# A change to a kernel

A Trainium2 kernel in raw Bass. Each change is traced through the code before it is run; then its result is given, and at the end why.

## The inputs

From the reference program:

~~~python
kernel_name = 'mk_lm_tower_d4_tok_ids512_r4_7ccc0a'
~~~

The reference program's inputs, by name, type and shape:

~~~text
x: int32 [8, 512]
L0_tok_conv_w: float32 [128, 8000, 3]
L0_attn_W_q: float32 [128, 128]
L0_attn_W_k: float32 [128, 128]
L0_attn_W_v: float32 [512, 128]
L0_attn_W_out: float32 [128, 512]
L0_ffn_gfc1_w: float32 [128, 128]
L0_ffn_gfc1_b: float32 [128]
L0_ffn_gfc2_w: float32 [8, 128]
L0_ffn_gfc2_b: float32 [8]
L0_ffn_W1: float32 [512, 128]
L0_ffn_b1: float32 [512]
L0_ffn_W2: float32 [128, 512]
L0_ffn_b2: float32 [128]
L0_ffn_ln_g: float32 [128]
L0_ffn_ln_b: float32 [128]
L0_ffn_tv_W1: float32 [8, 512, 128]
L0_ffn_tv_b1: float32 [8, 512]
L0_ffn_tv_W2: float32 [8, 128, 512]
L0_ffn_tv_b2: float32 [8, 128]
L0_ffn_tv_ln_g: float32 [8, 128]
L0_ffn_tv_ln_b: float32 [8, 128]
L1_attn_W_Q: float32 [128, 128]
L1_attn_W_K: float32 [128, 128]
L1_attn_W_V: float32 [128, 128]
L1_attn_W_G: float32 [128, 128]
L1_attn_W_O: float32 [128, 128]
L1_attn_gn_weight: float32 [128]
L1_attn_gn_bias: float32 [128]
L1_ffn_gate_weight: float32 [1, 128, 8]
L1_ffn_experts: float32 [8, 128, 128]
L2_attn_Wx: float32 [128, 64]
L2_attn_Wt: float32 [128, 64]
L2_attn_bt: float32 [64]
L2_attn_Wa: float32 [64, 1]
L2_attn_ba: float32 [1]
L2_ffn_router_w: float32 [8, 128]
L2_ffn_w_gate: float32 [8, 128, 256]
L2_ffn_w_up: float32 [8, 128, 256]
L2_ffn_w_down: float32 [8, 256, 128]
L3_attn_W: float32 [384, 128]
L3_attn_b: float32 [384]
L3_ffn_gate_w: float32 [64, 128]
L3_ffn_w1: float32 [64, 128, 64]
L3_ffn_w3: float32 [64, 128, 64]
L3_ffn_w2: float32 [64, 64, 128]
L3_ffn_sw1: float32 [128, 128]
L3_ffn_sw3: float32 [128, 128]
L3_ffn_sw2: float32 [128, 128]
~~~

## The kernel

This version passes the check below. Parts that the changes do not touch are left out, as marked.

~~~python
import numpy as np
import concourse.bass as bass
from concourse import mybir
from contextlib import ExitStack
F32 = mybir.dt.float32
I32 = mybir.dt.int32
U32 = mybir.dt.uint32
ALU = mybir.AluOpType
ACT = mybir.ActivationFunctionType
AX = mybir.AxisListType
P = 128
B, T, D = 8, 512, 128
NC_ = T // P
NT = B * NC_
# ... lines 15 to 18 left out
PAIRS = B // 2
# ... lines 20 to 29 left out
    def sb(self, name, shape, dtype=F32):
        return self.enter_context(self.nc.sbuf_tensor(name, shape, dtype))
# ... lines 32 to 36 left out
    def __init__(self, ctx, nc, name, per=0):
        self.sem = ctx.semaphore(name)
# ... lines 39 to 41 left out
def shape_constants():
# ... lines 43 to 48 left out
    out = {
# ... lines 50 to 57 left out
        "ones": np.ones((P, T)),
# ... lines 59 to 64 left out
class Memory:
    def __init__(self, ctx, nc, dram):
        self.ctx, self.nc, self.dram = ctx, nc, dram
        self.h_more = self.sb("h", [P, NT + 2 * NC_, D])
        self.h = self.h_more[:, 0:NT, :]
        self.bank = [ctx.enter_context(nc.psum_tensor(f"bank{n}", [P, T], F32)) for n in range(8)]
# ... lines 71 to 73 left out
    def sb(self, name, shape, dtype=F32):
        return self.ctx.enter_context(self.nc.sbuf_tensor(name, shape, dtype))
# ... lines 76 to 79 left out
    def load(self, layer, name):
        src = self.dram[name]
        self.load_log.append(name)
        t = layer.enter_context(self.nc.sbuf_tensor(f"w_{name}_{len(self.load_log)}", list(src.shape), src.dtype))
        s = layer.semaphore(f"loaded_{name}_{len(self.load_log)}")
# ... lines 85 to 90 left out
    def __init__(self, ctx, nc, m, tag, slots=(0, 1), tiles=NC_):
# ... lines 92 to 134 left out
def conv_attention_and_modulated_ffn(ctx, nc, m):
    S = range(2)
    w = m.w
    sig = lambda name, per=0: Signal(ctx, nc, "la_" + name, per)
# ... lines 139 to 146 left out
    ids = m.sb("ids", [P, NT], I32)
# ... lines 148 to 150 left out
    rows = m.big[:, 0:NT * TAPS * D].rearrange("p (n k) -> p n k", n=NT)
# ... lines 152 to 194 left out
    sig = lambda name, per=0: Signal(ctx, nc, "mf_" + name, per)
# ... lines 196 to 208 left out
    with nc.Block() as block:
        @block.sync
        def _(sp):
            for _, t, s, src in loads + rest + late:
# ... lines 213 to 216 left out
            for _, t, s, src in gate_loads:
# ... lines 218 to 221 left out
            for _, t, s, src in ahead:
# ... lines 223 to 226 left out
            for _, t, s, src in beside:
                sp.dma_start(t, src).then_inc(s, 16)
        @block.gpsimd
        def _(pool):
            pool.dma_start(ids[:, :], m.dram["ids"]).then_inc(ids_in.sem, 16)
            pool.wait_ge(ids_in.sem, 16)
            for n in range(NT):
# ... lines 234 to 255 left out
        def _(dve):
# ... lines 257 to 275 left out
            def totals(i):
                for s in S:
                    dve.wait_ge(k_phi.sem, k_phi.at(i, s + 1))
                    nc.vector.tensor_tensor_scan(EX[s][:, 0, :], w["ones"][:, :], KT(i, s), 0.0, ALU.mult, ALU.add).then_inc(z_sb.sem, 1)
# ... lines 280 to 358 left out
            def inputs(i):
# ... lines 360 to 374 left out
                for s in S:
                    nc.vector.tensor_scalar(gb2[s][:, :], w["ones"][:, 0:P], grow[:, 2 * i + s:2 * i + s + 1], w["gate_row"][:, 1:2],
# ... lines 377 to 403 left out
            for n in ("ones", "causal", "pair_mask", "parity"):
# ... lines 405 to 473 left out
        def _(act):
# ... lines 475 to 557 left out
        def _(pe):
# ... lines 559 to 744 left out
            for name, _, s, _ in loads:
# ... lines 746 to 830 left out
def retention_and_balanced_experts(ctx, nc, m):
    S = range(2)
    sig = lambda name, per: Signal(ctx, nc, "re_" + name, per)
# ... lines 834 to 878 left out
    sig = lambda name, per=0: Signal(ctx, nc, "be_" + name, per)
# ... lines 880 to 888 left out
    sig = lambda name, per=0: Signal(ctx, nc, "ap_" + name, per)
    axt_ps, axt_sb, kq_ps, kq_sb = sig("xt_ps"), sig("xt_sb"), sig("kq_ps"), sig("kq_sb")
    AB = m.bank[2:4]
    o = NT * (D + 1)
# ... lines 893 to 895 left out
    with nc.Block() as block:
        @block.sync
        def _(sp):
            for _, t, sem, src in late + ahead:
                sp.dma_start(t[:, :], src).then_inc(sem, 16)
        @block.gpsimd
        def _(pool):
# ... lines 903 to 927 left out
        def _(dve):
# ... lines 929 to 998 left out
            def selected(h):
# ... lines 1000 to 1005 left out
                link(nc.vector.tensor_tensor_scan(PRE[0:HE, :], w["ones"][0:HE, :], EQ[0:HE, :], 0.0, ALU.mult, ALU.add))
# ... lines 1007 to 1090 left out
            def some(count):
                for _ in range(count):
# ... lines 1093 to 1119 left out
        def _(act):
# ... lines 1121 to 1191 left out
        def _(pe):
# ... lines 1193 to 1308 left out
            def columns(h, k):
# ... lines 1310 to 1314 left out
                nc.tensor.matmul(OB[0][:, 0:NC_ * HE], w["ones"][:, 0:P], G8[h][:, :], start=True, stop=True).then_inc(col_ps.sem, 1)
# ... lines 1316 to 1413 left out
    def __init__(self, ctx, nc, m, tag, rows, E, per=1):
# ... lines 1415 to 1440 left out
def attention_and_experts(ctx, nc, m):
# ... lines 1442 to 1451 left out
    sig = lambda name, per: Signal(ctx, nc, "aa_" + name, per)
    XA = m.big[:, 0:NT * (D + 1)].rearrange("p (n d) -> p n d", d=D + 1)
    o = NT * (D + 1)
# ... lines 1455 to 1476 left out
    sig = lambda name, per: Signal(ctx, nc, "rf_" + name, per)
# ... lines 1478 to 1505 left out
    COUNT = PAIRS * NC_
    norm_c = Norm(ctx, nc, m, "bp", slots=(2, 3))
    sig = lambda name: Signal(ctx, nc, "bp_" + name, 2)
# ... lines 1509 to 1518 left out
    with nc.Block() as block:
        @block.sync
        def _(sp):
            for _, t, sem, src in late + ahead:
# ... lines 1523 to 1532 left out
        def _(pool):
# ... lines 1534 to 1536 left out
            for n in range(COUNT):
                if n == COUNT - 1:
# ... lines 1539 to 1541 left out
        def _(dve):
# ... lines 1543 to 1565 left out
            def chunk_front(step):
                if step == C_STATS:
                    dve.wait_ge(h_sb.sem, h_sb.at(COUNT - NC_, E))
# ... lines 1569 to 1572 left out
                for l in range(B):
                    if step == C_PRODUCTS[l]:
                        if l == 0:
                            dve.wait_ge(bq_sb.sem, 2)
                            dve.wait_ge(bk_sb.sem, 2)
                            dve.wait_ge(used.sem, used.at(COUNT - 1, CS))
# ... lines 1579 to 1581 left out
            def route(j, tile, step):
                logits, e2_at, shares = (LAST_LOGITS, LAST_E2, LAST_SHARES) if j == COUNT - 1 else (LOGITS, E2, SHARES)
# ... lines 1584 to 1659 left out
            for n in range(COUNT):
# ... lines 1661 to 1668 left out
            iteration(COUNT, None, tile_of(COUNT - 1), attention=False)
            for step in range(CS):
                units(COUNT - 1, CS + step)
                chunk_front(CS + step)
            dve.wait_ge(h_sb.sem, h_sb.at(COUNT - 1, E))
        @block.scalar
        def _(act):
# ... lines 1676 to 1678 left out
            def route(j, parity, step):
# ... lines 1680 to 1682 left out
                if step == (LAST_EXP if j == COUNT - 1 else EXP):
# ... lines 1684 to 1744 left out
            for n in range(COUNT):
                iteration(n, n // NC_, n % NC_)
            iteration(COUNT, None, 0, attention=False)
            for step in range(CS):
                units(COUNT - 1, CS + step)
        @block.tensor
        def _(pe):
# ... lines 1752 to 1857 left out
            for n in range(COUNT):
# ... lines 1859 to 1864 left out
            iteration(COUNT, (PAIRS - 1) * 2 * NC_, 0, attention=False)
            for step in range(CS):
                units(COUNT - 1, (COUNT - 1) % 2, CS + step)
def batch_attention(ctx, nc, m):
    S = range(2)
    sig = lambda name, per: Signal(ctx, nc, "ba_" + name, per)
# ... lines 1871 to 1903 left out
    with nc.Block() as block:
        @block.sync
        def _(sp):
            for _, t, s, src in ahead:
                sp.dma_start(t[:, :], src).then_inc(s, 16)
        @block.gpsimd
        def _(pool):
# ... lines 1911 to 1914 left out
        def _(dve):
# ... lines 1916 to 1967 left out
        def _(act):
# ... lines 1969 to 2000 left out
        def _(pe):
# ... lines 2002 to 2015 left out
                for s in S:
                    nc.tensor.matmul(KP[s][:, :], w["b_w"][:, D:2 * D], XT[s][:, :], start=True, stop=True).then_inc(k_ps.sem, 1)
                values(c)
            def values(c):
                for s in S:
                    if c:
                        pe.wait_ge(q_sb.sem, q_sb.at(c - 1, s + 1))
                    for k in range(NC_):
                        nc.tensor.matmul(VP[s][:, k * P:(k + 1) * P], (XT[s] if c else XC[s])[:, k * P:(k + 1) * P], w["b_w"][:, 2 * D:3 * D],
                                         start=k == 0, stop=False, skip_group_check=True)
                    last = nc.tensor.matmul(VP[s][:, :].rearrange("p (l d) -> p l d", d=D), w["first_row"][:, :],
                                            w["b_b"][:, :].rearrange("p (o d) -> p o d", o=1).broadcast_to([P, NC_, D]), start=False, stop=True,
                                            skip_group_check=True)
                    last.then_inc(v_ps.sem, 1)
            for c in range(NC_):
                for half in S:
                    if c:
                        pe.wait_ge(qk.sem, made(c, 4 * half + 4))
                    if c and half == 0:
                        pe.wait_ge(sh_sb.sem, sh_sb.at(c - 1, 1))
                    for b in S:
                        o = 24 - 16 * half - 8 * b
                        for g in range(4):
                            last = nc.tensor.matmul(SP[32 * g:32 * g + 32, :], w["head_win"][:, o:o + 32],
                                                    QK[4 * half + g].rearrange("p (a b t) -> p a b t", b=2, t=P)[:, :, b, :],
                                                    start=half == 0 and b == 0, stop=half == 1 and b == 1)
                    last.then_inc(sc_ps.sem, 1)
                pe.wait_ge(sh_sb.sem, sh_sb.at(c, 1))
                if c:
                    pe.wait_ge(st.sem, st.at(c - 1, 2))
                for a in range(4):
                    last = nc.tensor.transpose(SPT[:, :].rearrange("p (l a y) -> p a l y", l=L, a=4)[:, a, :, :], SH[:, a * P:(a + 1) * P], w["ident"][:, :])
                last.then_inc(sct_ps.sem, 1)
                if c == 0:
                    values(0)
                if c + 1 < NC_:
                    project(c + 1)
                for half in S:
                    pe.wait_ge(pv.sem, pv.at(c, 4 * half + 4))
                    if c:
                        pe.wait_ge(h_sb.sem, h_sb.at(c - 1, half + 1))
                    every = m.big[:, 4 * half * L * D:4 * (half + 1) * L * D].rearrange("p (l m d) -> p l m d", l=4, m=L)
                    for k in range(L):
                        last = nc.tensor.matmul(OUT[half][:, :].rearrange("p (l d) -> p l d", d=D), w["ident"][:, :], every[:, :, k, :],
                                                start=k == 0, stop=k == L - 1)
                    last.then_inc(sum_ps.sem, 1)
            for s in S:
                pe.wait_ge(norm_m.ready.sem, s + 1)
                for k in range(NC_):
                    last = nc.tensor.transpose(TURN[s][:, k * P:(k + 1) * P], MX[s][:, k, :], w["ident"][:, :])
                last.then_inc(mt_ps.sem, 1)
def capacity_mixture(ctx, nc, m):
    S = range(2)
    w = m.w
    named = lambda tag: lambda name, per=0: Signal(ctx, nc, tag + name, per)
    w13 = ctx.sb("w13", [P, CE, 2 * CH])
    w13_in, w2_in = ctx.semaphore("loaded_w13"), ctx.semaphore("loaded_w2")
    w2 = m.big[:, NT * D:NT * D + CE // 2 * 2 * D].rearrange("p (q n) -> p q n", n=2 * D)
    place_of = ctx.sb("place", [P, PAIRS, 4 * NC_])
    share = ctx.sb("share", [P, PAIRS, 4 * NC_])
    idx = ctx.sb("cc_idx", [P, PAIRS, 4 * NC_], I32)
    late = [(n, *m.load(ctx, n)) for n in ("iota", "earlier", "spare", "sw1", "sw3", "sw2")]
    sig = named("cr_")
    R8 = 2 * NC_
    R9 = R8 + 1
    XNA = m.big[:, 0:NT * D].rearrange("p (n d) -> p n d", d=D)
    GX = [m.XT, m.t512a]
    area = [m.KM[s][:, :, :].rearrange("p a t -> p (a t)") for s in S]
    ne = lambda v: v.rearrange("p (n e) -> p n e", e=CE)
    en = lambda v: v.rearrange("p (e n) -> p e n", n=R9)
    SC = [area[0][:, p * T:(p + 1) * T] for p in S]
    OH = [ne(area[0][:, (2 + k) * T:(3 + k) * T]) for k in S]
    M, INCL, KEEP = (area[1][:, n * CE * R9:(n + 1) * CE * R9] for n in range(3))
    v8 = ctx.sb("cr_v8", [P, R8, 8])
    i8 = ctx.sb("cr_i8", [P, R8, 8], U32)
    ids, pos, val, slot, alt, part_of = (ctx.sb("cr_" + n, [P, 2, R8]) for n in ("ids", "pos", "val", "slot", "alt", "part"))
    sidx = ctx.sb("cr_sidx", [P, PAIRS, 2 * R8], I32)
    vsum = ctx.sb("cr_vsum", [P, R8])
    norms = [Norm(ctx, nc, m, f"cr{p}", slots=(2 * p, 2 * p + 1)) for p in S]
    B_STEPS, C_STEPS = 8, 12
    gx_ps, gx_sb, lg_ps, sc_sb = sig("xt_ps", 2), sig("xt_sb", 2), sig("lg_ps", 1), sig("sc_sb", 1)
    bst, cst, cu_sb, pos_ps, idx_sb, kept = sig("bst", B_STEPS), sig("cst", C_STEPS), sig("cu_sb", 1), sig("pos_ps", 1), sig("idx_sb", 1), sig("kept", 1)
    scattered, keep_in = sig("scattered", 0), sig("keep_in", 0)
    nth = lambda i: i // 2 - (i % 2 == 0)
    TB = lambda i, s: m.bank[2 * (i % 2) + s]
    LG, COUNT = (lambda i: m.bank[4 + i % 2]), (lambda i: m.bank[6 + i % 2])
    tiles = lambda i, s: XNA[:, (2 * i + s) * NC_:(2 * i + s + 1) * NC_, :]
    sig = named("cs_")
    SG = [m.t512b[s][:, :] for s in S]
    SHARED_G = lambda i, s: (TB(i, 0), LG(i))[s]
    SHARED_U = lambda i, s: (TB(i, 1), COUNT(i))[s]
    SHARED_Y = SHARED_G
    sg_ps, su_ps, sg_sb, s1_sb, s2_sb, sy_ps, sh_sb = (sig(n, 2) for n in ("g_ps", "u_ps", "g_sb", "s1_sb", "s2_sb", "y_ps", "h_sb"))
    sig = named("ce_")
    UN, SLOTS, DEEP, ROOM = CE // 2, 8, 4, 2
    QC = CAP // P
    X = lambda u: m.KM[0][:, u % SLOTS, :]
    Y = lambda u: m.KM[1][:, u % SLOTS, :]
    XT = lambda u: m.XT[u % 2]
    TH = lambda u: m.t512a[u % 2][:, u // 2 % 2 * CAP:(u // 2 % 2 + 1) * CAP]
    AA = lambda u: m.t512b[u % 2][:, u // 2 % 2 * CAP:(u // 2 % 2 + 1) * CAP]
    x_in = [sig(f"x_in{u}", 16) for u in range(SLOTS)]
    y_out = [sig(f"y_out{u}", 16) for u in range(SLOTS)]
    x_free, xt_ps, xt_sb, gu_ps, th_sb, a_sb = (sig(n) for n in ("x_free", "xt_ps", "xt_sb", "gu_ps", "th_sb", "a_sb"))
    aa_sb, y_ps, y_sb = (sig(n) for n in ("aa_sb", "y_ps", "y_sb"))
    XP = lambda u: m.bank[u % 2]
    GU = lambda u: m.bank[2 + u % DEEP]
    YP = lambda u: m.bank[6 + u % 2]
    acf = lambda v: v.rearrange("p (a c f) -> p a c f", a=2, c=QC)
    rows = lambda t, u: t[u * 2 * CAP:(u + 1) * 2 * CAP, :].rearrange("(a p c) d -> p a (c d)", a=2, c=QC)
    nd = lambda v: v.rearrange("p (a n) -> p a n", a=2)
    sig = named("cc_")
    BACK = [m.KM[b // 2 % 2][:, 4 * (b % 2):4 * (b % 2) + 2, :].rearrange("p k (c d) -> p k c d", c=NC_) for b in range(4)]
    got = [[sig(f"got{b}_{k}") for k in range(2)] for b in range(B)]
    summed, first, stored = sig("summed"), sig("first"), sig("stored")
    with nc.Block() as block:
        @block.sync
        def _(sp):
            for _, t, sem, src in late:
                sp.dma_start(t[:, :], src).then_inc(sem, 16)
            sp.dma_start(w13[:, :, :].rearrange("p e n -> p (e n)"), m.dram["w13"]).then_inc(w13_in, 16)
            sp.dma_start(w2.rearrange("p q n -> p (q n)"), m.dram["w2_pairs"]).then_inc(w2_in, 16)
            sp.wait_ge(scattered.sem, 16 * 2 * NT)
            for u in range(UN):
                if u >= SLOTS:
                    sp.wait_ge(x_free.sem, u - SLOTS + 1)
                sp.dma_start(nd(X(u)), rows(m.queues, u)).then_inc(x_in[u % SLOTS].sem, 16)
            for b in range(B):
                sp.wait_ge(summed.sem, b + 1)
                sp.dma_start(m.out[b, :, :].rearrange("(c p) d -> p c d", p=P), m.h[:, b * NC_:(b + 1) * NC_, :]).then_inc(stored.sem, 16)
            sp.wait_ge(stored.sem, 16 * B)
        @block.gpsimd
        def _(pool):
            def scatter(i):
                if i:
                    pool.wait_ge(norms[i % 2].ready.sem, norms[i % 2].ready.at(nth(i), 2))
                pool.wait_ge(idx_sb.sem, i + 1)
                for s in S:
                    for c in range(NC_):
                        if i == 0 and s == 0 and c == NC_ - 1:
                            root(3)
                        for k in range(2):
                            q = k * R8 + s * NC_ + c
                            pool.indirect_dma_start(
                                out=m.queues, out_offset=bass.IndirectOffsetOnAxis(ap=sidx[:, i, q:q + 1].bitcast(U32), axis=0),
                                in_=tiles(i, s)[:, c, :], in_offset=None).then_inc(scattered.sem, 16)
            root = lambda i: norms[i % 2].gpsimd(pool, nth(i))
            nc.gpsimd.memset(KEEP, 1.0).then_inc(keep_in.sem, 1)
            pool.wait_ge(keep_in.sem, 1)
            nc.gpsimd.memset(en(KEEP)[:, :, 0:1], 0.0).then_inc(keep_in.sem, 1)
            root(1)
            pool.wait_ge(m.queues_zero, 16)
            root(2)
            for i in range(PAIRS):
                scatter(i)
            for u in range(UN):
                pool.wait_ge(y_sb.sem, u + 1)
                pool.dma_start(rows(m.results, u), nd(Y(u))).then_inc(y_out[u % SLOTS].sem, 16)
            for u in range(SLOTS):
                pool.wait_ge(y_out[u].sem, 16 * UN // SLOTS)
            pool.wait_ge(kept.sem, 2 * PAIRS)
            for b in range(B):
                if b >= 4:
                    pool.wait_ge(summed.sem, b - 3)
                for k in range(2):
                    for c in range(NC_):
                        q = k * R8 + b % 2 * NC_ + c
                        pool.indirect_dma_start(
                            out=BACK[b % 4][:, k, c, :], out_offset=None, in_=m.results,
                            in_offset=bass.IndirectOffsetOnAxis(ap=idx[:, b // 2, q:q + 1].bitcast(U32), axis=0)).then_inc(got[b][k].sem, 16)
        @block.vector
        def _(dve):
            def stats(i):
                norms[i % 2].vector_stats(dve, nth(i), norms[i % 2].pair(i))
                norms[i % 2].vector_aggr(dve, nth(i))
            def scale(i):
                norms[i % 2].vector_scale(dve, nth(i), norms[i % 2].pair(i), [tiles(i, s) for s in S])
            def choose(i):
                n = [0]
                def link(ins):
                    n[0] += 1
                    ins.then_inc(bst.sem, 1)
                    dve.wait_ge(bst.sem, bst.at(i, n[0]))
                sc = ne(SC[i % 2])
                over = lambda v: v.rearrange("p (n o) -> p n o", o=1).broadcast_to([P, R8, CE])
                iota = w["iota"][:, :].rearrange("p (o e) -> p o e", o=1).broadcast_to([P, R8, CE])
                dve.wait_ge(sc_sb.sem, i + 1)
                for t in range(R8):
                    last = nc.vector.max(v8[:, t, :], sc[:, t, :])
                link(last)
                for t in range(R8):
                    last = nc.vector.max_index(i8[:, t, :], v8[:, t, :], sc[:, t, :])
                link(last)
                link(nc.vector.tensor_copy(ids[:, :, :].rearrange("p k n -> p n k"), i8[:, :, 0:2]))
                for k in range(2):
                    last = nc.vector.tensor_tensor(OH[k], iota, over(ids[:, k, :]), ALU.is_equal)
                link(last)
                if i:
                    link(nc.vector.tensor_copy(en(M)[:, :, 0], en(INCL)[:, :, R8]))
                else:
                    link(nc.vector.memset(en(M)[:, :, 0], 0.0))
                link(nc.vector.tensor_tensor(en(M)[:, :, 1:R9].rearrange("p e n -> p n e"), OH[0], OH[1], ALU.add))
                nc.vector.tensor_tensor_scan(INCL, KEEP, M, 0.0, ALU.mult, ALU.add).then_inc(cu_sb.sem, 1)
                link(nc.vector.tensor_tensor(vsum[:, :], v8[:, :, 0], v8[:, :, 1], ALU.add))
                link(nc.vector.tensor_scalar(vsum[:, :], vsum[:, :], 1e-20, None, ALU.add))
                assert n[0] == B_STEPS
            def place(i):
                n = [0]
                def link(ins):
                    n[0] += 1
                    ins.then_inc(cst.sem, 1)
                    dve.wait_ge(cst.sem, cst.at(i, n[0]))
                kn = lambda v: v.rearrange("p o (k n) -> p (o k) n", k=2)
                spare = w["spare"][:, i * 2 * R8:(i + 1) * 2 * R8].rearrange("p (k n) -> p k n", k=2)
                dve.wait_ge(pos_ps.sem, i + 1)
                count = ne(COUNT(i)[:, :])
                for k in range(2):
                    link(nc.vector.tensor_tensor(OH[k], OH[k], count, ALU.mult))
                for k in range(2):
                    link(nc.vector.tensor_reduce(pos[:, k, :], OH[k], AX.X, ALU.add))
                link(nc.vector.scalar_tensor_tensor(slot[:, :, :], ids[:, :, :], float(CAP), pos[:, :, :], ALU.mult, ALU.add))
                link(nc.vector.tensor_scalar(val[:, :, :], pos[:, :, :], float(CAP), None, ALU.is_lt))
                link(nc.vector.tensor_tensor(alt[:, :, :], slot[:, :, :], spare, ALU.subtract))
                link(nc.vector.tensor_tensor(alt[:, :, :], alt[:, :, :], val[:, :, :], ALU.mult))
# ... lines 2240 to 2310 left out
            last_part(UN - 1)
            dve.wait_ge(sh_sb.sem, sh_sb.at(PAIRS - 1, 2))
            for b in range(B):
                routed_sum(b)
        @block.scalar
        def _(act):
            def scores(i):
                for s in S if i else ():
                    act.wait_ge(gx_ps.sem, gx_ps.at(i - 1, s + 1))
                    if i >= 2:
                        act.wait_ge(su_ps.sem, su_ps.at(i - 2, s + 1))
                    nc.scalar.copy(GX[i % 2][s][:, :], TB(i, s)[:, :]).then_inc(gx_sb.sem, 1)
                act.wait_ge(lg_ps.sem, i + 1)
                if i >= 2:
                    act.wait_ge(cu_sb.sem, i - 1)
                nc.scalar.activation(SC[i % 2], LG(i)[:, :], ACT.Sigmoid).then_inc(sc_sb.sem, 1)
            def shared_gate(i):
                for s in S:
                    act.wait_ge(sg_ps.sem, sg_ps.at(i, s + 1))
                    if i:
                        act.wait_ge(sy_ps.sem, sy_ps.at(i - 1, s + 1))
                    nc.scalar.activation(SG[s], SHARED_G(i, s)[:, :], ACT.Sigmoid).then_inc(sg_sb.sem, 1)
            scores(0)
            scores(1)
            for i in range(PAIRS):
                shared_gate(i)
                if i + 2 < PAIRS:
                    scores(i + 2)
            act.wait_ge(su_ps.sem, su_ps.at(PAIRS - 1, 2))
            for u in range(UN + 1):
                if u < UN:
                    act.wait_ge(xt_ps.sem, u + 1)
                    if u >= ROOM:
                        act.wait_ge(gu_ps.sem, u - ROOM + 1)
                    nc.scalar.copy(XT(u)[:, :], XP(u)[:, :]).then_inc(xt_sb.sem, 1)
                if u >= 1:
                    v = u - 1
                    act.wait_ge(gu_ps.sem, v + 1)
                    if v >= DEEP:
                        act.wait_ge(aa_sb.sem, v - DEEP + 1)
                    nc.scalar.activation(TH(v), GU(v)[:, 0:CAP], ACT.Tanh, scale=0.5).then_inc(th_sb.sem, 1)
        @block.tensor
        def _(pe):
            def gate(i):
                for s in S if i else ():
                    pe.wait_ge(norms[i % 2].ready.sem, norms[i % 2].ready.at(nth(i), s + 1))
                    if i >= 2:
                        pe.wait_ge(sh_sb.sem, sh_sb.at(i - 2, 2))
                    for c in range(NC_):
                        last = nc.tensor.transpose(TB(i, s)[:, c * P:(c + 1) * P], tiles(i, s)[:, c, :], w["ident"][:, :])
                    last.then_inc(gx_ps.sem, 1)
                for s in S:
                    if i:
                        pe.wait_ge(gx_sb.sem, gx_sb.at(i - 1, s + 1))
                    for c in range(NC_):
                        n = s * NC_ + c
                        last = nc.tensor.matmul(LG(i)[:, n * CE:(n + 1) * CE], GX[i % 2][s][:, c * P:(c + 1) * P], w["c_gate"][:, :], start=True, stop=True)
                last.then_inc(lg_ps.sem, 1)
            def count(i):
                pe.wait_ge(cu_sb.sem, i + 1)
                if i >= 2:
                    pe.wait_ge(s2_sb.sem, s2_sb.at(i - 2, 2))
                into = ne(COUNT(i)[:, :])
                nc.tensor.matmul(into, w["earlier"][:, :], en(M)[:, :, 1:R9].rearrange("p e n -> p n e"), start=True, stop=False)
                nc.tensor.matmul(into, w["ones"][:, 0:P], en(INCL)[:, :, 0:R8].rearrange("p e n -> p n e"), start=False, stop=True).then_inc(pos_ps.sem, 1)
            def shared_hidden(i):
                for s in S:
                    if s == 0:
                        if i:
                            pe.wait_ge(gx_sb.sem, gx_sb.at(i - 1, 2))
                    else:
                        pe.wait_ge(sc_sb.sem, i + 1)
                    nc.tensor.matmul(SHARED_G(i, s)[:, :], w["sw1"][:, :], GX[i % 2][s][:, :], start=True, stop=True).then_inc(sg_ps.sem, 1)
                for s in S:
                    if s == 1:
                        pe.wait_ge(cst.sem, cst.at(i, 2))
                    nc.tensor.matmul(SHARED_U(i, s)[:, :], w["sw3"][:, :], GX[i % 2][s][:, :], start=True, stop=True).then_inc(su_ps.sem, 1)
            def shared_out(i):
                for s in S:
                    pe.wait_ge(s2_sb.sem, s2_sb.at(i, s + 1))
# ... lines 2391 to 2399 stand in the diff
                pe.wait_ge(m.loaded[name], 16)
            shared_hidden(0)
            shared_out(0)
            gate(2)
            count(1)
            for i in range(1, PAIRS - 1):
                shared_hidden(i)
                count(i + 1)
                shared_out(i)
                if i + 2 < PAIRS:
                    gate(i + 2)
            shared_hidden(PAIRS - 1)
            shared_out(PAIRS - 1)
# ... lines 2413 to 2418 stand in the diff
                    if u >= ROOM:
                        pe.wait_ge(xt_sb.sem, u - ROOM + 1)
                    for n in range(2 * QC):
                        last = nc.tensor.transpose(XP(u)[:, n * P:(n + 1) * P], X(u)[:, n * P:(n + 1) * P], w["ident"][:, :])
                    last.then_inc(xt_ps.sem, 1)
                if 1 <= u <= UN:
                    v = u - 1
                    pe.wait_ge(xt_sb.sem, v + 1)
                    if v >= DEEP:
                        pe.wait_ge(aa_sb.sem, v - DEEP + 1)
                    for k in range(2):
                        for a in range(2):
                            last = nc.tensor.matmul(GU(v)[a * CH:(a + 1) * CH, k * CAP:(k + 1) * CAP], w13[:, 2 * v + a, k * CH:(k + 1) * CH],
                                                    XT(v)[:, a * CAP:(a + 1) * CAP], start=True, stop=True)
                            if k == a == 0:
                                last.then_inc(x_free.sem, 1)
                    last.then_inc(gu_ps.sem, 1)
                if u >= 3:
                    v = u - 3
                    pe.wait_ge(aa_sb.sem, v + 1)
                    if v >= ROOM:
                        pe.wait_ge(y_sb.sem, v - ROOM + 1)
                    for c in range(QC):
                        last = nc.tensor.matmul(YP(v)[:, c * 2 * D:(c + 1) * 2 * D], AA(v)[:, c * P:(c + 1) * P], w2[:, v, :], start=True, stop=True)
                    last.then_inc(y_ps.sem, 1)
def workspace(m):
    m.big = m.sb("big", [P, 12288 + 0])
    m.nstat = [m.sb(f"nstat{s}", [P, NC_, 6]) for s in range(4)]
    m.nmv = [m.sb(f"nmv{s}", [P, NC_, 2]) for s in range(4)]
    m.nrstd = [m.sb(f"nrstd{s}", [P, NC_]) for s in range(4)]
    m.fence = m.sb("fence", [P, 4])
    m.pool_fence = m.sb("pool_fence", [P, 2])
    m.minus_half = m.sb("minus_half", [P, 64])
    m.XN = [m.sb(f"XN{s}", [P, NC_, D]) for s in range(2)]
    m.XT = [m.sb(f"XT{s}", [P, T]) for s in range(2)]
    m.t512a = [m.sb(f"t512a{s}", [P, T]) for s in range(2)]
    m.t512b = [m.sb(f"t512b{s}", [P, T]) for s in range(2)]
    m.t512c = [m.sb(f"t512c{s}", [P, 2, T]) for s in range(2)]
    m.KM = [m.sb(f"KM{s}", [P, NH, T]) for s in range(2)]
    m.A = [m.big[:, s * 4 * T:(s + 1) * 4 * T].rearrange("p (a c t) -> p a c t", a=4, c=NC_) for s in range(2)]
    o = 8 * T
    m.V = [m.big[:, o + s * 4 * T:o + (s + 1) * 4 * T].rearrange("p (c n) -> p c n", c=NC_) for s in range(2)]
    o = 16 * T
    m.OT = [m.big[:, o + s * 4 * T:o + (s + 1) * 4 * T].rearrange("p (g n) -> p g n", g=NC_) for s in range(2)]
    m.XNA = m.big[:, 0:8 * T].rearrange("p (n d) -> p n d", d=D)
    m.XTA = m.big[:, 8 * T:16 * T]
    m.KTOK = [m.sb(f"KTOK{s}", [P, 3, D]) for s in range(2)]
    m.ST = [m.sb(f"ST{s}", [P, 3, T]) for s in range(2)]
def build(nc, dram, out, upto=None):
    whole = Layer(nc)
    with whole:
        m = Memory(whole, nc, dram)
        workspace(m)
        m.out = out
        m.queues = nc.dram_tensor("queues", (CE * CAP + 2 * NT * P, D), F32).ap()
        m.results = nc.dram_tensor("results", (CE * CAP, D), F32).ap()
        m.zeros = m.sb("zeros", [P, T])
        m.queues_zero = whole.semaphore("queues_zero")
        m.early = ["ones", "causal", "same_head", "head_col", "wq", "wk", "wv", "wout"]
        with nc.Block() as block:
            @block.gpsimd
            def _(pool):
                nc.gpsimd.memset(m.minus_half[:, :], -0.5)
                nc.gpsimd.memset(m.zeros[:, :], 0.0)
                nc.gpsimd.memset(m.h_more[:, NT:NT + 2 * NC_, :], 0.0)
        for layer in LAYERS[:upto]:
            own = Layer(nc)
            layer(own, nc, m)
            own.end()
        if upto is not None:
            stored = whole.semaphore("stored")
            with nc.Block() as block:
                @block.sync
                def _(sp):
                    sp.dma_start(out.rearrange("b (c p) d -> p (b c) d", p=P), m.h[:, :, :]).then_inc(stored, 16)
                    sp.wait_ge(stored, 16)
LAYERS = [conv_attention_and_modulated_ffn, retention_and_balanced_experts, attention_and_experts,
          batch_attention, capacity_mixture]
def laid_out(inputs):
    a = {k: np.asarray(v) for k, v in inputs.items()}
    row = lambda x: np.ascontiguousarray(x)
    out = dict(shape_constants())
    out["ids"] = row(a["x"].reshape(NT, P).T)
# ... lines 2502 to 2561 left out
    out["spare"] = row((CE * CAP + np.arange(2 * NT)[None, :] * P + p[:, None]).astype(np.float32))
# ... lines 2563 to 2583 left out
~~~

## The check

Each version is built for the chip and then run in the instruction-level simulator with its race detector on. The run must end, and the outputs must be finite and agree with the reference within bounds. A version can fail by a data race, a semaphore race, a deadlock, NaN or inf, wrong values, a read of memory that it has not written, or a refusal by the build. The simulator fills memory that was never written with NaN and refuses most reads of bytes that still belong to an earlier tile.

## Change 1, to the kernel above

~~~diff
--- before.py
+++ after.py
@@ -2391,9 +2391,13 @@
                     for c in range(NC_):
                         last = nc.tensor.matmul(SHARED_Y(i, s)[:, c * P:(c + 1) * P], SG[s][:, c * P:(c + 1) * P], w["sw2"][:, :], start=True, stop=True)
                     last.then_inc(sy_ps.sem, 1)
+            def warm(bank, count):
+                for _ in range(count):
+                    nc.tensor.matmul(bank[:, :], w["ones"][:, 0:P], w["ones"][:, :], start=True, stop=True)
             pe.wait_ge(m.loaded["c_gate"], 16)
             gate(0)
             pe.wait_ge(m.loaded["earlier"], 16)
+            warm(COUNT(0), 12)
             count(0)
             gate(1)
             for name in ("sw1", "sw3", "sw2"):
@@ -2413,6 +2417,8 @@
             pe.wait_ge(sh_sb.sem, sh_sb.at(PAIRS - 1, 2))
             pe.wait_ge(w13_in, 16)
             pe.wait_ge(w2_in, 16)
+            pe.wait_ge(scattered.sem, 16 * (2 * NT - 4))
+            warm(m.bank[7], 14)
             for u in range(UN + 3):
                 if u < UN:
                     pe.wait_ge(x_in[u % SLOTS].sem, 16 * (u // SLOTS + 1))
~~~

### Trace

1. Hunk by hunk.
 - Hunk 1 adds `warm(bank, count)`, which issues `count` PE matmuls with stationary `w["ones"][:, 0:P]` and moving `w["ones"][:, :]` into all of one bank. It is called as `warm(COUNT(0), 12)`, on bank 6, between the wait for `earlier` and `count(0)`.
 - Hunk 2 adds `pe.wait_ge(scattered.sem, 16 * (2 * NT - 4))` and `warm(m.bank[7], 14)` before the expert loop.

2. Operands of `warm`. The stationary operand is [128, 128] and the moving one [128, 512], since `"ones": np.ones((P, T))` with T = 512. The output is `psum_tensor(f"bank{n}", [P, T], F32)`: 512 fp32, or 2 KiB. The Trainium skill's PSUM page allows exactly one bank per matmul output, so the shape is legal. Each product is 128.0 and finite. `w["ones"]` is read over its full width by `tensor_tensor_scan` in the first layer, and its first 128 columns by PE in `count`. It is therefore loaded well before this layer, and no printed line rewrites it.

3. Is bank 6 free at the first warm? In this block `gate(0)` makes no transposes (`for s in S if i else ()`) and writes only `LG(0)`, bank 4. The first printed use of bank 6 is `count(0)`. Leftover readers could only belong to the preceding layer. `gate(0)` itself reads `GX[0]` with no wait on its producer and overwrites bank 4 after only the `c_gate` load, so the code rests on the boundary between `nc.Block()`s to order layers. Warm sits under that same boundary.

4. Does warm corrupt `count(0)`? The 12 matmuls leave 128.0 and set bits in bank 6. `count(0)` then waits `cu_sb` ≥ 1 and issues its first matmul with `start=True` over `ne(COUNT(0)[:, :])`, all 512 columns. That clears the bits and overwrites, and the second matmul adds. PE matmuls write in program order. DVE reads the bank only after `pos_ps` ≥ 1, which the second matmul increments. Values stand.

5. Bank 7 at the second warm. Its users are `COUNT(1)`, `COUNT(3)` and `SHARED_U(i, 1)` for odd i. The last is `SHARED_U(3, 1)`. PE has already passed `pe.wait_ge(sh_sb.sem, sh_sb.at(PAIRS - 1, 2))`, i.e. 8 shared results. The DVE body producing those is left out; by its names the product `s2_sb` precedes `sh_sb`. Afterwards `YP(1)` is bank 7, written at u = 4 by matmuls with `start=True`. Each overwrites its own 256 columns (two of them if `CAP` is 256, as 2·CAP columns of a 512-wide bank suggest). Nothing of the 128.0 remains in what is read.

6. Can the new wait hang? Scatters per i: 2 values of s, 4 of c, 2 of k, so 16; over i = 0..3, 64 DMAs, final value 1024. The new threshold is 16·60 = 960, which is reachable. `scatter(3)` waits `idx_sb` ≥ 4 and a norm, which rest on PE's `count(3)` and transposes, both issued earlier on PE. Nothing in the scatter needs the later PE loop. No cycle.

7. Which increments satisfy 960? The only other wait on this semaphore is SP's `pe`-independent `sp.wait_ge(scattered.sem, 16 * 2 * NT)`, 1024, the full total, met only by all 64. For 960, the last pair's DMAs, numbers 49 to 64, are issued by the pool loop with no wait on `scattered` between them. On the final trips for s = 1, c = 2 and 3, numbers 61 to 64 may be in flight with 57 to 60.

8. Is there an order that makes 960 mean "the first 60"? The Trainium skill's DMA page says each of 16 engines posts its own +1 independently, and that when two DMAs in flight share a semaphore, a later one's early increments can fill the count. It also says DMAs through the same engine are not ordered. So 960 may be met by DMAs 1–60, or by 1–59 plus 64, or by mixed parts. Different increments can meet this wait.

9. Does any data depend on it? `warm` reads only `ones` and writes bank 7; `X(u)` still arrives through `x_in`, behind SP's full wait. So the numbers would come out right. The defect lies in the semaphore protocol itself. Elsewhere the printed code splits in-flight streams (`x_in`, `y_out`, `got` per slot) or waits for totals (`stored` at 16·B).

10. Weighing. The warm matmuls look sound in shape, bank and order. The partial wait on `scattered.sem` at 960 of 1024 is ambiguous on every schedule the code allows, and no line closes it. The forecast is a report of a semaphore race; the remaining doubt is whether the detector treats DMAs of one pool queue as ordered.

Verdict before the run: it fails with a semaphore race (chance of passing: 13 in 100).

### Result

The version failed with a semaphore race.

~~~text
SemaphoreRace: PE (I-19590) waits for semaphore $160 cr_scattered >= 960, which can be met by Pool (I-17960) (incremented it to 16), Pool (I-17963) (incremented it to 32), Pool (I-17966) (incremented it to 48), Pool (I-17969) (incremented it to 64), Pool (I-17972) (incremented it to 80), Pool (I-17975) (incremented it to 96), Pool (I-17982) (incremented it to 112), Pool (I-17985) (incremented it to 128), Pool (I-17988) (incremented it to 144), Pool (I-17991) (incremented it to 160), Pool (I-17994) (incremented it to 176), Pool (I-17997) (incremented it to 192), Pool (I-18000) (incremented it to 208), Pool (I-18003) (incremented it to 224), Pool (I-18006) (incremented it to 240), Pool (I-18009) (incremented it to 256), Pool (I-18014) (incremented it to 272), Pool (I-18017) (incremented it to 288), Pool (I-18020) (incremented it to 304), Pool (I-18023) (incremented it to 320), Pool (I-1802
~~~

## Trying a fix

Steps 7 and 8 found this fault: PE's added wait for cr_scattered >= 960 is 16 * 60 of 64 increments, and the message, cut after Pool's 320, lists Pool DMAs that can meet it. The repair waits for the full 1024, as SP does. No other printed place repeats the slip.

~~~diff
--- before.py
+++ after.py
@@ -2418,5 +2418,5 @@
             pe.wait_ge(w13_in, 16)
             pe.wait_ge(w2_in, 16)
-            pe.wait_ge(scattered.sem, 16 * (2 * NT - 4))
+            pe.wait_ge(scattered.sem, 16 * 2 * NT)
             warm(m.bank[7], 14)
             for u in range(UN + 3):
~~~

At 1024 all 64 scatter increments are needed, so no subset or later increment can stand in for another. The scatters depend only on PE work issued before this wait, so it is reachable, and SP waits for the same total. The warm matmuls still precede the expert loop. What remains is a fault the first report hid, above all left-out readers of bank 6 or bank 7; the block boundary and the sh_sb wait make that unlikely. Chance of passing: 92 in 100.

The patched version passed the check.

The run confirms that the full total clears the report with both `warm` calls kept; it was not run on a chip. The patch cures the fault. It gives up the overlap of the second warm-up with whichever scatters are still in flight at 960, though `warm` reads nothing they write. Neither `warm` call was tested alone. That the scatters depend only on earlier PE work rests partly on left-out DVE and norm lines.

## Why change 1 failed

Where a wait counts increments of DMAs still in flight, an increment that it did not count is safe only when it is ordered after the wait or after the increments that the wait counted. The last four scatters are ordered after neither: Pool issues them without waiting, and nothing orders DMAs across engines. The message names Pool's scatters as increments that can meet the wait, and the Trainium skill's DMA page says that a later DMA's engine completions can fill the count of an earlier one.

Before the change the only printed wait on `scattered` was SP's, for `16 * 2 * NT`, a total that leaves no increment uncounted.

On a chip the count would be just as ambiguous, but only the checker objects: the printed `warm` reads `ones` and overwrites bank 7, and the queue data stays behind SP's full wait and `x_in` (not run).

The trace in hindsight. The forecast was right. Steps 7 and 8 decided it, and their counts hold.

Step 7's claim of "the only other wait" holds for the printed lines; part of the DVE body is left out. Steps 5 and 6 likewise lean on unseen DVE and norm lines, for `sh_sb` and for what `idx_sb` and the norm rest on.

The result settles the doubt left in step 10: the checker does not treat the increments of DMAs issued in turn by Pool as ordered. The patched version, which keeps both warm calls, supports steps 2 to 5.

To carry over. When a change adds a wait for at least a count, look for increments that the count leaves out. Where the wait counts increments of DMAs still in flight, each must be ordered after the wait or after the increments that the wait counts. For DMAs in flight together, issue from one queue does not give that order, so a partial count does not say which of them have landed; a count of the full total leaves none out.
